# A change to a kernel

A Trainium2 kernel in Tile for eight cores. Each change is traced through the code before it is run; then its result is given, and at the end why.

## The inputs

From the reference program:

~~~python
kernel_name = 'mk_seq_postln_d1_jaxref_r4_43dfb8'
~~~

The reference program's inputs, by name, type and shape, before any split over the cores:

~~~text
L0_attn_x: bfloat16 [8, 1024, 256]
L0_attn_Wq: bfloat16 [256, 1024]
L0_attn_bq: bfloat16 [1024]
L0_attn_Wk: bfloat16 [256, 1024]
L0_attn_bk: bfloat16 [1024]
L0_attn_Wv: bfloat16 [256, 1024]
L0_attn_bv: bfloat16 [1024]
L0_attn_Wo: bfloat16 [1024, 256]
L0_attn_bo: bfloat16 [256]
L0_ffn_in_proj_w: bfloat16 [768, 256]
L0_ffn_in_proj_b: bfloat16 [768]
L0_ffn_out_proj_w: bfloat16 [256, 256]
L0_ffn_out_proj_b: bfloat16 [256]
L0_ffn_ln1_g: bfloat16 [256]
L0_ffn_ln1_b: bfloat16 [256]
L0_ffn_ln2_g: bfloat16 [256]
L0_ffn_ln2_b: bfloat16 [256]
L0_ffn_wg: bfloat16 [256, 8]
L0_ffn_w1: bfloat16 [8, 256, 1024]
L0_ffn_b1: bfloat16 [8, 1024]
L0_ffn_w2: bfloat16 [8, 1024, 256]
L0_ffn_b2: bfloat16 [8, 256]
~~~

## The kernel

This version passes the check below. Parts that the changes do not touch are left out, as marked.

~~~python
import ml_dtypes
import numpy as np
import concourse.bass as bass
from concourse import mybir
from concourse.kernels.custom_comms.operand import DstId, remote_transfer
from concourse.libnrt import PhysicalAddress, get_dma_mask_from_physical, logical_to_physical_core_id
BF = mybir.dt.bfloat16
F32 = mybir.dt.float32
I16 = mybir.dt.int16
ALU = mybir.AluOpType
AF = mybir.ActivationFunctionType
AX = mybir.AxisListType
NT = 8
GROUPS = [list(range(8))]
MESH = ("core_a", "core_b", "hbm")
MASK_LAG, RED_LAG = 3, 6
UNITS = [[(0, 0)], [(1, 0), (7, 56)], [(2, 0), (6, 48)], [(3, 0), (5, 40)], [(4, 0)]]
def input_shard_spec():
    return {
        "L0_attn_x": (None, MESH, None),
        "L0_ffn_w1": (MESH, None, None),
        "L0_ffn_b1": (MESH, None),
        "L0_ffn_w2": (MESH, None, None),
        "L0_ffn_b2": (MESH, None),
    }
def to_root(arm):
    first = arm.logical - arm.logical % 8
    phys = [logical_to_physical_core_id(first + r, arm.node_id_4, trn_type="TRN2") for r in range(8)]
    return arm.logical % 8, phys[0], [get_dma_mask_from_physical(p, phys[0]) for p in phys]
def _constants():
    p = np.arange(128)
# ... lines 32 to 45 left out
    c["iota8"] = np.tile(np.arange(8.0), (128, 1))
# ... lines 47 to 49 left out
    small["cmask"] = np.tile((np.arange(8)[None, :] < np.arange(8)[:, None]).reshape(1, 64), (8, 1))
    f = lambda d: {k: np.ascontiguousarray(np.asarray(v, dtype=np.float32)) for k, v in d.items()}
    return f(c), f(small)
def kernel(tc, ins, outs):
    nc = tc.nc
    out = outs[0]
    x_in = ins["L0_attn_x"]
    big, small = _constants()
    from contextlib import ExitStack
    es = ExitStack()
    with es:
        cst = es.enter_context(tc.sbuf_pool(name="cst", bufs=1))
        wk = es.enter_context(tc.sbuf_pool(name="wk", bufs=1))
        wpool = es.enter_context(tc.sbuf_pool(name="wpool", bufs=13))
        xpool = es.enter_context(tc.sbuf_pool(name="xpool", bufs=6))
        opool = es.enter_context(tc.sbuf_pool(name="opool", bufs=2))
        wk2 = es.enter_context(tc.sbuf_pool(name="wk2", bufs=2))
        ps_s = es.enter_context(tc.psum_pool(name="ps_s", bufs=2))
        ps_r = es.enter_context(tc.psum_pool(name="ps_r", bufs=1))
        ps_m = es.enter_context(tc.psum_pool(name="ps_m", bufs=2))
        def bass_split(v, o):
            return bass.AP(tensor=v.tensor, offset=v.offset, ap=[list(v.ap[0]), list(v.ap[1]), [o, 2], [1, 8]])
        live = [0]
        def acquire():
            while live[0] >= 2:
                yield 1
            live[0] += 1
        def release():
            live[0] -= 1
        def misc(shape, dtype, name):
            return ps_m.tile(shape, dtype, name=name, tag="misc")
# ... lines 81 to 84 left out
        W = cat.shape[1]
        ctab = nc.inline_tensor(np.ascontiguousarray(cat.astype(bf)), name="ctab")
        cbf = cst.tile([128, W], BF, name="cbf")
# ... lines 88 to 94 left out
        seg = cst.tile([128, 2, 512], BF, name="seg")
# ... lines 96 to 99 left out
        cf = cst.tile([128, 145], F32, name="cf")
        identf, iota8, nhalf, vonef = cf[:, 0:128], cf[:, 128:136], cf[:, 136:137], cf[:, 137:145]
        stab = nc.inline_tensor(np.concatenate([small["ltl"], small["ltd"], small["cmask"]], axis=1), name="stab")
        sm = cst.tile([8, 320], F32, name="sm")
        x1_all = cst.tile([128, NT, 256], BF, name="x1_all")
        y1_all = cst.tile([128, NT, 256], BF, name="y1_all")
        moe_all = cst.tile([128, NT, 256], BF, name="moe_all")
        scr = [t[:].rearrange("p j d -> p (j d)") for t in (x1_all, y1_all, moe_all)]
        XT = {}
        def load_x(j):
            XT[j] = xpool.tile([128, 256], BF, name="xt")
            for z in range(2):
                nc.sync.dma_start(XT[j][z * 64:(z + 1) * 64], x_in[z * 4:(z + 1) * 4].rearrange("l (n j) d -> j l n d", j=NT)[j])
        wq_p = cst.tile([128, 2, 1024], BF, name="wq_p")
        wk_p = cst.tile([128, 2, 1024], BF, name="wk_p")
        wv_p = cst.tile([128, 2, 1024], BF, name="wv_p")
        bqk = cst.tile([128, 2, 1024], BF, name="bqk")
# ... lines 117 to 123 left out
        bvr = wk.tile([8, 16, 8], BF, name="bvr")
        nc.sync.dma_start(bvr[:], ins["L0_attn_bv"][:].rearrange("(h b k) -> b h k", b=8, k=8))
        nc.sync.dma_start(cf[:], ftab[:, :])
        KBb = cst.tile([128, 2, 8, 2, 4, 8, 16], BF, name="KBb")
        KB = [KBb[:, i] for i in range(2)]
        QB = [cst.tile([128, 8, 2, 4, 64], BF, name=f"QB{i}") for i in range(2)]
        VB = [cst.tile([128, 8, 4, 2, 64], BF, name=f"VB{i}") for i in range(2)]
        kslot = wk.tile([128, 8, 16], BF, name="kslot")
        def init_blocks(i, eng):
            eng.memset(QB[i][:], 0.0)
            eng.memset(VB[i][:], 0.0)
            if i == 0:
                eng.tensor_copy(kslot[:], cs["kneg"].rearrange("p (h u) -> p h u", u=1).to_broadcast([128, 8, 16]))
            eng.tensor_copy(KB[i].rearrange("p g c a h e -> p (g c a) (h e)"),
                            kslot[:].rearrange("p (o h) e -> p o (h e)", o=1).to_broadcast([128, 64, 128]))
            eng.tensor_copy(VB[i][:].rearrange("p b g c m -> p (b g c) m")[:, :, 0:8],
                            cs["vone"].rearrange("p (o h) -> p o h", o=1).to_broadcast([128, 64, 8]))
# ... lines 141 to 146 left out
        bv_t = cst.tile([128, 8], BF, name="bv_t")
# ... lines 148 to 150 left out
        def late_inputs():
# ... lines 152 to 158 left out
            bqk2b = wk.tile([128, 4], BF, name="bqk2b")
# ... lines 160 to 165 left out
            wg_b = wk.tile([128, 2, 8], BF, name="wg_b")
# ... lines 167 to 172 left out
        wo_t = cst.tile([128, 8, 256], BF, name="wo_t")
        bias_rows = cst.tile([128, 3, 256], BF, name="bias_rows")
        bqk2 = cst.tile([128, 4], F32, name="bqk2")
        gb = cst.tile([128, 4, 256], BF, name="gb")
        wg_f = cst.tile([128, 2, 8], F32, name="wg_f")
        qz = [cst.tile([128, 4, 128], BF, name=f"qz{i}") for i in range(2)]
        vxs = [cst.tile([128, 4, 65], BF, name=f"vx{i}") for i in range(2)]
        oh_all = cst.tile([128, NT, 8], BF, name="oh_all")
        ohsum = cst.tile([128, NT + 1, 8], BF, name="ohsum")
        Ks = [nc.dram_tensor(f"Ks{j}", [8, 128, 128], BF) for j in range(NT)]
        Qs = [nc.dram_tensor(f"Qs{j}", [16, 128, 128], BF) for j in range(NT)]
        OHD = [nc.dram_tensor(f"OHD{j}", [8, 128], BF) for j in range(NT)]
        ND = [nc.dram_tensor(f"ND{j}", [16, 128, 128], BF) for j in range(NT)]
        w12_all = cst.tile([128, 8, 512], BF, name="w12_all")
        bb8 = cst.tile([8, 256], BF, name="bb8")
        def expert_weights():
            w1s = scr[0].rearrange("p (a f) -> p a f", a=2)
            nc.gpsimd.dma_start(w1s, ins["L0_ffn_w1"][0].rearrange("(a p) f -> p a f", p=128))
            w2s = scr[1].rearrange("p (a f) -> p a f", a=8)
            nc.gpsimd.dma_start(w2s, ins["L0_ffn_w2"][0].rearrange("(a p) f -> p a f", p=128))
            b1s = wk.tile([128, 8], BF, name="b1s")
            with nc.allow_non_contiguous_dma(reason="bias permutes"):
                nc.sync.dma_start(b1s[:], ins["L0_ffn_b1"][0].rearrange("(a p) -> p a", p=128))
            b2s = wk.tile([1, 256], BF, name="b2s")
            nc.sync.dma_start(b2s[:], ins["L0_ffn_b2"][:, :])
            w1T = scr[2].rearrange("p (a f) -> p a f", a=8)
            for q in range(4):
                pt = misc([128, 2, 2, 128], BF, "pt")
                for f in range(2):
                    for a in range(2):
                        nc.tensor.transpose(pt[:, f, a], w1s[:, a, (q * 2 + f) * 128:(q * 2 + f + 1) * 128], ident)
                nc.vector.tensor_copy(w1T[:, q * 2:q * 2 + 2], pt[:].rearrange("p f a d -> p f (a d)"))
            mine = wk.tile([128, 512], BF, name="mine")
            pw = misc([128, 2, 256], F32, "pw")
            for a in range(2):
                for f in range(8):
                    nc.tensor.matmul(pw[:, a], lhsT=w1T[:, f, a * 128:(a + 1) * 128], rhs=w2s[:, f], start=f == 0, stop=f == 7)
            nc.vector.tensor_copy(mine[:], pw[:].rearrange("p a d -> p (a d)"))
            pb = misc([1, 256], F32, "pb")
            for f in range(8):
                nc.tensor.matmul(pb[:], lhsT=b1s[:, f:f + 1], rhs=w2s[:, f], start=f == 0, stop=f == 7)
            bbm = wk.tile([1, 256], BF, name="bbm")
            nc.vector.tensor_tensor(out=bbm[:], in0=pb[:], in1=b2s[:], op=ALU.add)
            bb_all = wk.tile([1, 8, 256], BF, name="bb_all", tag="s4k")
            with tc.collective(replica_groups=GROUPS, shared_outs=[w12_all[:], bb_all[:]], sems=2) as cc:
                s0, s1 = cc.sems
                cc.remote_dma_broadcast_einops(w12_all[:], mine[:], remote_sem=s0, repeat="R p f -> S p R f")
                cc.remote_dma_broadcast_einops(bb_all[:], bbm[:], remote_sem=s1, repeat="R p f -> S p R f")
                cc.wait_inc(s0, 16, acquire=[w12_all[:]])
                cc.wait_inc(s1, 16, acquire=[bb_all[:]])
            bbd = nc.dram_tensor("bbd", [8, 256], BF)
            nc.sync.dma_start(bbd[:, :].rearrange("(o e) f -> o e f", o=1), bb_all[:])
            nc.sync.dma_start(bb8[:], bbd[:, :])
        winT = cst.tile([128, 2, 768], BF, name="winT")
        woutT = cst.tile([128, 2, 256], BF, name="woutT")
        def proj_weights():
            wi = wk.tile([128, 6, 256], BF, name="wi", tag="s4k")
            nc.gpsimd.dma_start(wi[:], ins["L0_ffn_in_proj_w"][:, :].rearrange("(a p) f -> p a f", p=128))
            for h in range(3):
                pt = misc([128, 2, 2, 128], BF, "pt")
                for a in range(2):
                    for d in range(2):
                        nc.tensor.transpose(pt[:, d, a], wi[:, h * 2 + a, d * 128:(d + 1) * 128], ident)
                nc.vector.tensor_scalar(out=winT[:, :, h * 256:(h + 1) * 256], in0=pt[:].rearrange("p d a f -> p d (a f)"),
                                        scalar1=0.125 if h == 0 else 1.0, scalar2=None, op0=ALU.mult)
            wo2 = wk.tile([128, 2, 256], BF, name="wo2", tag="t1")
            nc.gpsimd.dma_start(wo2[:], ins["L0_ffn_out_proj_w"][:, :].rearrange("(a p) f -> p a f", p=128))
            pt = misc([128, 2, 2, 128], BF, "pt")
            for a in range(2):
                for d in range(2):
                    nc.tensor.transpose(pt[:, d, a], wo2[:, a, d * 128:(d + 1) * 128], ident)
            nc.vector.tensor_copy(woutT[:], pt[:].rearrange("p d a f -> p d (a f)"))
        def transposed(src, name):
            yield from acquire()
            pt = misc([128, 2, 128], BF, name + "_pt")
            for a in range(2):
                nc.tensor.transpose(pt[:, a], src[:, a * 128:(a + 1) * 128], ident)
            yield 1
            t = (wk2 if name == "xT" else wk).tile([128, 2, 128], BF, name=name + "_T", tag=name + "_T")
            nc.vector.tensor_copy(t[:], pt[:])
            release()
            yield 2
            return t
        VT = {}
        def proj(xT, wt, ch):
            pp = misc([128, 512], F32, "pp")
            for a in range(2):
                nc.tensor.matmul(pp[:], lhsT=xT[:, a], rhs=wt[:, a, ch * 512:(ch + 1) * 512], start=a == 0, stop=a == 1)
            return pp
        def proj_evac(pp, which, dst, c):
            nc.vector.tensor_tensor(
                out=dst[:, 0:1024].rearrange("p (h c q) -> p h c q", h=8, c=2)[:, :, c],
                in0=pp[:].rearrange("p (h q) -> p h q", h=8),
                in1=bqk[:, which, c * 512:(c + 1) * 512].rearrange("p (h q) -> p h q", h=8), op=ALU.add)
        def stage_a(j):
            xT = yield from transposed(XT[j][:], "xT")
            kn = wk.tile([128, 1024], BF, name="kn")
            qm = wk.tile([128, 2048], BF, name="qm")
            kp = wk.tile([128, 1024], BF, name="kp", tag="kp")
            for c in range(2):
                yield from acquire()
                pp = proj(xT, wk_p, c)
                yield 1
                proj_evac(pp, 1, kn, c)
                release()
                yield 1
            (nc.scalar.copy if j == 0 else nc.gpsimd.tensor_copy)(
                kp[:].rearrange("p (s k b) -> p s b k", k=8, b=2), kn[:].rearrange("p (s b k) -> p s b k", k=8, b=2))
            nc.sync.dma_start(Ks[j][:, :, :].rearrange("h t e -> t h e"), kp[:].rearrange("t (h e) -> t h e", h=8))
            pmns = [wk.tile([128, 512], BF, name=f"pmn{i}") for i in range(2)]
            for c in range(2):
                yield from acquire()
                pp = proj(xT, wq_p, c)
                hs = slice(c * 512, (c + 1) * 512)
                nc.vector.tensor_tensor_scan(out=qm[:, 1024 + c * 512:1536 + c * 512], data0=seg[:, 0], data1=kn[:, hs], initial=-1e30, op0=ALU.add, op1=ALU.max)
                yield 1
                proj_evac(pp, 0, qm, c)
                release()
                yield 1
                nc.vector.tensor_tensor_scan(out=pmns[c][:], data0=seg[:, 1], data1=kn[:, hs], initial=1e30, op0=ALU.add, op1=ALU.min)
                yield 1
            for c in range(2):
                hs = slice(c * 512, (c + 1) * 512)
                pmx, pmn = qm[:, 1024 + c * 512:1536 + c * 512], pmns[c]
                nc.vector.tensor_tensor(out=pmx, in0=pmx, in1=qm[:, hs], op=ALU.mult)
                nc.vector.tensor_tensor(out=pmn[:], in0=pmn[:], in1=qm[:, hs], op=ALU.mult)
                nc.vector.tensor_tensor(out=pmx, in0=pmx, in1=pmn[:], op=ALU.max)
                yield 1
            nc.sync.dma_start(Qs[j][:, :, :].rearrange("h t e -> t h e"), qm[:].rearrange("t (h e) -> t h e", h=16))
            vt = wk2.tile([128, 2, 8, 8, 8], BF, name="vt")
            for bh in range(2):
                yield from acquire()
                pv = misc([128, 4, 128], F32, "pv")
                for b4 in range(4):
                    kb = bh * 4 + b4
                    for a in range(2):
                        nc.tensor.matmul(pv[:, b4], lhsT=wv_p[:, a, kb * 128:(kb + 1) * 128], rhs=xT[:, a], start=a == 0, stop=a == 1)
                yield 1
                for hf in range(2):
                    nc.vector.tensor_tensor(
                        out=vt[:, hf, bh * 4:bh * 4 + 4],
                        in0=pv[:].rearrange("p b (l g) -> p b g l", l=8)[:, :, hf * 8:hf * 8 + 8],
                        in1=bv_t[:, bh * 4:bh * 4 + 4].rearrange("p (b o u) -> p b o u", o=1, u=1).to_broadcast([128, 4, 8, 8]), op=ALU.add)
                release()
                VT[j] = vt
                yield 1
        def load_half(j, hf):
            i = (2 * j + hf) % 2
            kbv = KB[i].rearrange("(p x h) g c a e f -> x h p (g c a) e f", p=8, x=2)
            for h in range(8):
                nc.sync.dma_start(kbv[0, h][:, :, h, :],
                                  Ks[j][h].rearrange("(l g) (a e) -> l g a e", l=8, e=16)[:, hf * 8:hf * 8 + 8].rearrange("l g a e -> l (g a) e"))
            qeng = nc.scalar if j == 0 and hf == 0 else nc.sync
            for l in range(8):
                qeng.dma_start(QB[i][l * 16:(l + 1) * 16].rearrange("p g c t q -> p (g c) t q")[:, :, l % 4, :],
                               Qs[j][:, l * 16 + hf * 8:l * 16 + hf * 8 + 8, :].rearrange("h g (c q) -> h (g c) q", c=2))
        def build_v(j, hf, sc):
            vt = VT[j]
            for h in range(8):
                yield
                nc.gpsimd.tensor_scalar(
                    out=VB[sc][:].rearrange("p b g c m -> p b (g c) m")[:, :, :, 8 + h * 4:12 + h * 4],
                    in0=vt[:, hf, :, sc * 4:sc * 4 + 4].rearrange("p b g (c t) -> p b (g c) t", c=2),
                    scalar1=vonef[:, h:h + 1], scalar2=None, op0=ALU.mult)
        def score_buf(i, sc, u, hf):
            g0 = sc * 4
            wd = 64 if u < 4 else 32
            ps = ps_s.tile([128, 2, 512], F32, name="ps")
            for gg in range(2 if u < 4 else 4):
                g = g0 + hf * 2 + gg
                for kb, o in UNITS[u]:
# ... lines 344 to 351 left out
            w = wpool.tile([128, 2, 512], BF, name="w")
            nc.scalar.activation(w[:], ps[:], AF.Exp)
            return w
        def mask_buf(u, w):
            wd = 64 if u < 4 else 32
            v = w[:].rearrange("p r (t q) -> p (r t) q", q=wd)
            o = UNITS[u][-1][1]
            if o == 0:
                v = v[:, :, 0:8]
                m = cs["mmask"].rearrange("p (o q) -> p o q", o=1).to_broadcast([128, 1024 // wd, 8])
            else:
                v = bass_split(v, o)
                m = cs["mmask"].rearrange("p (o u q) -> p o u q", o=1, u=1).to_broadcast([128, 1024 // wd, 2, 8])
            nc.vector.tensor_tensor(out=v, in0=v, in1=m, op=ALU.min)
        def reduce_part(pr, sc, gp, u, wt):
            wd = 64 if u < 4 else 32
            for gg in range(2):
                g4 = gp * 2 + gg
                gi = gg if u < 4 else g4
                for kb, o in UNITS[u]:
                    n = 64 - 8 * kb
                    for c in range(2):
                        for r in range(2):
                            rhs = wt[r * 64:(r + 1) * 64, c, gi * 4 * wd:(gi + 1) * 4 * wd].rearrange("p (t q) -> p t q", t=4)[:, :, o:o + n]
                            nc.tensor.matmul(
                                pr[c * 64:(c + 1) * 64, r, gg * 256:(gg + 1) * 256].rearrange("p (t q) -> p t q", t=4)[:, :, 8 * kb:64],
                                lhsT=VB[sc][r * 64:(r + 1) * 64, kb, g4, c, :],
                                rhs=rhs, start=kb == 0 and gg == 0, stop=kb in (4, 7), skip_group_check=True, tile_position=(r * 64, c * 64))
        def evac(pr, sc, gp, o_t):
            ev = nc.scalar.copy if gp else nc.vector.tensor_copy
            gl = sc * 4 + gp * 2
            ev(o_t[:, :, gl:gl + 2].rearrange("p t g r q -> p r g t q"), pr[:].rearrange("p r (g t q) -> p r g t q", g=2, t=4))
        def reduce_super(sc, wl, o_t):
            pr = ps_r.tile([128, 2, 512], F32, name="pr")
# ... lines 386 to 395 left out
            pr = ps_r.tile([128, 2, 512], F32, name="pr")
# ... lines 397 to 404 left out
        def store_half(j, hf, o_t):
            o_f = o_t[:].rearrange("p t g r q -> p t (g r q)")
            nv = ND[j][:, :, :].rearrange("h (l g) e -> h l (g e)", l=8)[:, :, hf * 1024:(hf + 1) * 1024]
            for c in range(2):
                eng = nc.scalar if c and j == NT - 1 and hf == 1 else nc.sync
                eng.dma_start(nv[8:16, c * 4:c * 4 + 4], o_f[c * 64:c * 64 + 8])
                for t in range(4):
                    eng.dma_start(nv[0:8, c * 4 + t], o_f[c * 64 + 8 + t:c * 64 + 40 + t:4, t])
        def ln_stats(src, name):
            st = wk2.tile([128, 6], F32, name=name + "_st", tag="ln_st")
            nc.vector.bn_stats(st[:], src)
            mv = wk2.tile([128, 2], F32, name=name + "_mv", tag="ln_mv")
            nc.vector.bn_aggr(mv[:], st[:])
            rs = wk2.tile([128, 1], F32, name=name + "_rs", tag="ln_rs")
            nc.gpsimd.tensor_scalar(out=rs[:], in0=mv[:, 1:2], scalar1=1e-5, scalar2=None, op0=ALU.add)
            nc.gpsimd.tensor_tensor(out=rs[:], in0=rs[:], in1=nhalf, op=ALU.pow)
            return mv, rs
        def ln_apply(dst, src, mv, rs):
            nc.vector.tensor_scalar(out=dst, in0=src, scalar1=mv[:, 0:1], scalar2=rs[:], op0=ALU.subtract, op1=ALU.mult)
        def stage_b(j):
            nd = wk.tile([128, 16, 128], BF, name="nd")
            nc.sync.dma_start(nd[:], ND[j][:, :, :].rearrange("h t e -> t h e"))
            yield 8
            den, at = nd[:, 8:16], nd[:, 0:8]
            rc = wk.tile([128, 8, 128], BF, name="rc", tag="s2kb")
            tn = wk.tile([128, 8, 128], BF, name="tn", tag="kp")
            nc.vector.tensor_scalar(out=rc[:].bitcast(I16), in0=den.bitcast(I16), scalar1=-1.0, scalar2=float(0x7EF3), op0=ALU.mult, op1=ALU.add)
            for it in range(2):
                nc.vector.tensor_tensor(out=tn[:], in0=den, in1=rc[:], op=ALU.mult)
                yield 1
                nc.vector.tensor_scalar(out=tn[:], in0=tn[:], scalar1=-1.0, scalar2=2.0, op0=ALU.mult, op1=ALU.add)
                nc.vector.tensor_tensor(out=rc[:], in0=rc[:], in1=tn[:], op=ALU.mult)
                yield 1
            nc.vector.tensor_tensor(out=at, in0=at, in1=rc[:], op=ALU.mult)
            yield 3
            yield from acquire()
            pt = misc([128, 8, 128], BF, "at_pt")
            for h in range(8):
                nc.tensor.transpose(pt[:, h], at[:, h], ident)
            yield 1
            atT = wk.tile([128, 8, 128], BF, name="atT", tag="s2kb")
            nc.vector.tensor_copy(atT[:], pt[:])
            release()
            yield 2
            yield from acquire()
            po = misc([128, 256], F32, "po")
            for h in range(8):
                nc.tensor.matmul(po[:], lhsT=atT[:, h], rhs=wo_t[:, h], start=h == 0, stop=False)
            nc.tensor.matmul(po[:], lhsT=cs["row0"], rhs=bias_rows[:, 0], start=False, stop=True)
            yield 2
            t1 = wk.tile([128, 256], F32, name="t1")
            nc.vector.tensor_tensor(out=t1[:], in0=po[:], in1=XT[j][:], op=ALU.add)
            release()
            mv, rs = ln_stats(t1[:], "ln0")
            yield 4
            x1f = wk.tile([128, 256], F32, name="x1f")
            ln_apply(x1f[:], t1[:], mv, rs)
            nc.vector.tensor_copy(x1_all[:, j], x1f[:])
            yield 2
            x1T = yield from transposed(x1_all[:, j], "x1T")
            yield from acquire()
            pq = misc([128, 4, 128], F32, "pq")
            pqk = [pq[:, 0:2], pq[:, 2:4]]
            for z in range(2):
                for pr_ in range(2):
                    for a in range(2):
                        nc.tensor.matmul(pqk[z][:, pr_], lhsT=winT[:, a, z * 256 + pr_ * 128:z * 256 + (pr_ + 1) * 128], rhs=x1T[:, a], start=a == 0, stop=a == 1)
            yield 1
            qzt = qz[j % 2]
            bq = bqk2[:].rearrange("p (z r o) -> p z r o", z=2, o=1)
            for par in range(2):
                hs = slice(par * 64, par * 64 + 64)
                nc.vector.tensor_tensor(out=qzt[hs].rearrange("p (r e) t -> p r e t", e=2)[:, :, par], in0=pqk[0][hs],
                                        in1=bq[hs, 0].to_broadcast([64, 2, 128]), op=ALU.add)
            kx = wk.tile([128, 2, 128], BF, name="kx")
            nc.vector.tensor_tensor(out=kx[:], in0=pqk[1], in1=bq[:, 1].to_broadcast([128, 2, 128]), op=ALU.add)
            release()
            yield 2
            vx = vxs[j % 2]
            yield from acquire()
            pv = misc([128, 256], F32, "pv2")
            for a in range(2):
                nc.tensor.matmul(pv[:], lhsT=x1T[:, a], rhs=winT[:, a, 512:768], start=a == 0, stop=False)
            nc.tensor.matmul(pv[:], lhsT=cs["row0"], rhs=bias_rows[:, 1], start=False, stop=True)
            yield 1
            nc.vector.tensor_copy(vx[:, :, 0:64], pv[:].rearrange("p (h q) -> p h q", h=4))
            release()
            yield from acquire()
            pS = misc([128, 4, 128], F32, "pS")
            nc.tensor.matmul(pS[:], lhsT=ident, rhs=cs["amask"].rearrange("p (o i) -> p o i", o=1).to_broadcast([128, 4, 128]), start=True, stop=False, skip_group_check=True)
            for h in range(4):
                nc.tensor.matmul(pS[:, h], lhsT=qzt[:, h], rhs=kx[:, h // 2], start=False, stop=True, skip_group_check=True)
            yield 1
            rm = wk2.tile([128, 4], F32, name="rm")
            nc.vector.reduce_max(rm[:], pS[:], axis=AX.X)
            ms = wk.tile([128, 4, 128], F32, name="ms", tag="s2kb")
# ... lines 501 to 503 left out
            pe = wk.tile([128, 4, 128], BF, name="pe")
            nc.scalar.activation(pe[:], ms[:], AF.Exp)
            yield 2
            yield from acquire()
            pt = misc([128, 4, 128], BF, "pe_pt")
            for h in range(4):
                nc.tensor.transpose(pt[:, h], pe[:, h], ident)
            yield 1
            peT = wk.tile([128, 4, 128], BF, name="peT")
            nc.vector.tensor_copy(peT[:], pt[:])
            release()
            yield 3
            yield from acquire()
            pa = misc([128, 4, 65], F32, "pa")
            for h in range(4):
                nc.tensor.matmul(pa[:, h], lhsT=peT[:, h], rhs=vx[:, h], start=True, stop=True)
            yield 1
            ri = wk2.tile([128, 4], F32, name="ri")
            nc.vector.reciprocal(ri[:], pa[:, :, 64])
            ob = wk.tile([128, 256], BF, name="ob")
            nc.vector.tensor_tensor(out=ob[:].rearrange("p (h q) -> p h q", h=4), in0=pa[:, :, 0:64],
                                    in1=ri[:].rearrange("p (h o) -> p h o", o=1).to_broadcast([128, 4, 64]), op=ALU.mult)
            release()
            yield 3
            oT = yield from transposed(ob[:], "oT")
            yield from acquire()
            pj = misc([128, 256], F32, "pj")
            for a in range(2):
                nc.tensor.matmul(pj[:], lhsT=oT[:, a], rhs=woutT[:, a], start=a == 0, stop=False)
            nc.tensor.matmul(pj[:], lhsT=cs["row0"], rhs=bias_rows[:, 2], start=False, stop=True)
            yield 1
            t2 = wk.tile([128, 256], F32, name="t2")
            nc.vector.tensor_tensor(out=t2[:], in0=pj[:], in1=x1f[:], op=ALU.add)
            release()
            mv, rs = ln_stats(t2[:], "ln1")
            yield 4
            y1f = wk.tile([128, 256], F32, name="y1f")
            nc.vector.scalar_tensor_tensor(out=t2[:], in0=t2[:], scalar=mv[:, 0:1], in1=gb[:, 0], op0=ALU.subtract, op1=ALU.mult)
            nc.vector.scalar_tensor_tensor(out=y1f[:], in0=t2[:], scalar=rs[:], in1=gb[:, 1], op0=ALU.mult, op1=ALU.add)
            nc.gpsimd.tensor_copy(y1_all[:, j], y1f[:])
            yield 3
            yield from acquire()
            pt = misc([128, 2, 128], F32, "y1_pt")
            for a in range(2):
                nc.tensor.transpose(pt[:, a], y1f[:, a * 128:(a + 1) * 128], identf)
            yield 1
            y1T = wk.tile([128, 2, 128], F32, name="y1T")
            nc.vector.tensor_copy(y1T[:], pt[:])
            release()
            y1Tb = wk.tile([128, 2, 128], BF, name="y1Tb")
            nc.gpsimd.tensor_copy(y1Tb[:], y1T[:])
            yield 3
            yield from acquire()
            pg = misc([128, 8], F32, "pg")
            for a in range(2):
                nc.tensor.matmul(pg[:], lhsT=y1T[:, a], rhs=wg_f[:, a], start=a == 0, stop=a == 1)
            yield 2
            lg = wk2.tile([128, 8], F32, name="lg")
            nc.vector.tensor_copy(lg[:], pg[:])
            release()
            mx = wk2.tile([128, 8], F32, name="mx")
            ix = wk2.tile([128, 8], mybir.dt.uint32, name="ix")
            nc.vector.max(mx[:], lg[:])
            nc.vector.max_index(out=ix[:], in_max=mx[:], in_values=lg[:])
            ixf = wk2.tile([128, 1], F32, name="ixf")
            nc.vector.tensor_copy(ixf[:], ix[:, 0:1])
            oh = oh_all[:, j]
            nc.vector.tensor_scalar(out=oh, in0=iota8, scalar1=ixf[:], scalar2=None, op0=ALU.is_equal)
            nc.vector.tensor_tensor(out=ohsum[:, j + 1], in0=ohsum[:, j], in1=oh, op=ALU.add)
            ls = wk2.tile([128, 8], F32, name="ls")
            nc.vector.tensor_scalar(out=ls[:], in0=lg[:], scalar1=mx[:, 0:1], scalar2=None, op0=ALU.subtract)
            yield 2
            ex = wk2.tile([128, 8], F32, name="ex")
            gs = wk2.tile([128, 1], F32, name="gs")
            nc.scalar.activation(ex[:], ls[:], AF.Exp, accum_out=gs[:])
            yield from acquire()
            pt = misc([8, 128], BF, "oh_pt")
            nc.tensor.transpose(pt[:], oh, ident)
            if j == NT - 1:
                yield from acquire()
                cap_counts()
            yield 2 if j < NT - 1 else 0
            ohT = wk.tile([8, 128], BF, name="ohT")
            nc.vector.tensor_copy(ohT[:], pt[:])
            release()
            gate = wk2.tile([128, 1], F32, name="gate")
            ym = wk.tile([128, 2, 8, 128], BF, name="ym", tag="s4k")
            if j < NT - 2:
                nc.vector.reciprocal(gate[:], gs[:])
                mb = wk.tile([128, 8, 128], BF, name="mb", tag="s2k")
                nc.sync.dma_start(OHD[j][:, :], ohT[:])
                nc.sync.dma_start(mb[:], OHD[j][:, :].rearrange("(o e) t -> o e t", o=1).to_broadcast([128, 8, 128]))
                yield 10
                for a in range(2):
                    nc.vector.tensor_tensor(out=ym[:, a], in0=mb[:], in1=y1Tb[:, a].rearrange("p (o t) -> p o t", o=1).to_broadcast([128, 8, 128]), op=ALU.mult)
                    yield 1
                yield 3
            else:
                om = wk.tile([8, 8, 128], BF, name="om", tag="s2k")
# ... lines 603 to 607 left out
                for eh in range(2):
                    yield from acquire()
                    pb = misc([128, 4, 128], F32, "pbc")
                    nc.tensor.matmul(pb[:], lhsT=ones8[:], rhs=om[:, eh * 4:eh * 4 + 4], start=True, stop=True)
# ... lines 612 to 614 left out
                    release()
                    if j == NT - 1 and eh == 0:
                        cap_sums()
                yield 1
            if j == NT - 1:
                yield from acquire()
                cap_keep()
            yield from acquire()
            py = misc([128, 256], F32, "py")
            for e in range(8):
                for a in range(2):
                    nc.tensor.matmul(py[:], lhsT=ym[:, a, e], rhs=w12_all[:, e, a * 256:(a + 1) * 256], start=e == 0 and a == 0, stop=False)
                if e == 3:
                    yield 1
            nc.tensor.matmul(py[:], lhsT=ohT[:], rhs=bb8[:], start=False, stop=True)
            yield 2
            if j < NT - 1:
                nc.vector.tensor_scalar(out=moe_all[:, j], in0=py[:], scalar1=gate[:], scalar2=None, op0=ALU.mult)
                release()
                done_b.add(j)
            else:
                fin["py"], fin["gate"] = py, gate
        for _ in stage_a(0):
            pass
        load_half(0, 0)
        for j in range(1, 3):
            load_x(j)
# ... lines 642 to 645 left out
        cmask = wk.tile([8, 8], F32, name="cmask_t")
        nc.vector.tensor_copy(cmask[:], sm[:, bass.ds(256 + pid * 8, 8)])
        ones8 = wk.tile([8, 128], BF, name="ones8")
        nc.gpsimd.memset(ones8[:], 1.0)
        done_b, fin = set(), {}
        sta, stb = [], []
        red, vq, masks = [], [], []
        slot = [0]
        def at_slot(t, gen):
            while slot[0] < t:
                yield
            yield from gen
        def advance(q):
            while q:
                if next(q[0], "end") == "end":
                    q.pop(0)
                    continue
                return
        def flush_masks(keep):
            while len(masks) > keep:
                mask_buf(*masks.pop(0))
        def step(lst, slow=0):
            for it in list(lst):
                while it[1] <= slot[0]:
                    d = next(it[0], "end")
                    if d == "end":
                        lst.remove(it)
                        break
                    it[1] = slot[0] + (1 if slot[0] > 36 * (NT - 1) + 4 else max(d, slow))
        def pump():
            slot[0] += 1
            advance(red)
            advance(vq)
            step(stb)
            step(sta, 2)
        def finish(j, hf, o_t):
            store_half(j, hf, o_t)
            if hf == 1 and j < NT - 1:
                stb.append([stage_b(j), slot[0] + 4])
            yield
        def main_loop():
# ... lines 687 to 691 left out
            for j in range(NT):
                for hf in range(2):
                    i = (2 * j + hf) % 2
                    o_t = opool.tile([128, 4, 8, 2, 64], BF, name="o_t")
                    for sc in range(2):
                        wl = []
                        for n, (u, gp) in enumerate([(0, 0), (1, 0), (2, 0), (3, 0), (4, 0), (0, 1), (1, 1), (2, 1), (3, 1)]):
# ... lines 699 to 701 left out
                            flush_masks(MASK_LAG)
                            if n == 0 and sc == 0 and hf == 0:
                                if 3 <= j + 2 < NT:
                                    load_x(j + 2)
                                if j == 0:
                                    sta.append([stage_a(1), slot[0] + 1])
                                load_half(j, 1)
                            if n == 3 and sc == 0 and hf == 1 and j + 1 < NT:
                                while sta:
                                    sta[0][1] = 0
                                    step(sta)
                                load_half(j + 1, 0)
                                if j + 2 < NT:
                                    sta.append([stage_a(j + 2), slot[0] + 2])
                            if n == 6 and 1 <= k and k + 1 < len(nxt):
                                vq.append(build_v(*nxt[k + 1]))
                            if n == 0:
                                red.append(at_slot(slot[0] + 3 + RED_LAG, reduce_super(sc, wl, o_t)))
                            pump()
                        k += 1
                    red.append(finish(j, hf, o_t))
            flush_masks(0)
            while red:
                advance(red)
        call = wk.tile([8, 8, 8], F32, name="call")
        ta = wk.tile([8, 2, 8], F32, name="ta")
        keep = wk.tile([128, 2, NT], F32, name="keep")
        PIECES = [(0, 2), (2, 4), (4, 6), (6, 8)]
# ... lines 730 to 733 left out
        def cap_counts():
            pc = misc([8, 8], F32, "pc")
            nc.tensor.matmul(pc[:], lhsT=cs["sell"], rhs=ohsum[:, NT], start=True, stop=True)
            cnt = wk.tile([8, 8], F32, name="cnt")
            nc.vector.tensor_copy(cnt[:], pc[:])
            release()
            cc = fin["cc"]
            cc.remote_dma_broadcast_einops(call[:], cnt[:], remote_sem=cc.sems[0], repeat="R p f -> S p R f")
            cc.wait_inc(cc.sems[0], 16, acquire=[call[:]])
        def cap_sums():
            nc.vector.reduce_sum(ta[:, 0], call[:].rearrange("p r e -> p e r"), axis=AX.X)
            cm2 = wk.tile([8, 8, 8], F32, name="cm2")
            nc.vector.tensor_tensor(out=cm2[:], in0=call[:], in1=cmask[:].rearrange("p (r o) -> p r o", o=1).to_broadcast([8, 8, 8]), op=ALU.mult)
            nc.vector.reduce_sum(ta[:, 1], cm2[:].rearrange("p r e -> p e r"), axis=AX.X)
        def cap_keep():
# ... lines 749 to 752 left out
            bse = wk.tile([128, 8], F32, name="bse")
            nc.vector.tensor_copy(bse[:], pbase[:])
            release()
            ob = wk.tile([128, NT, 8], F32, name="ohbase")
            nc.vector.tensor_tensor(out=ob[:], in0=ohsum[:, 0:NT], in1=bse[:].rearrange("p (o e) -> p o e", o=1).to_broadcast([128, NT, 8]), op=ALU.add)
            nc.vector.tensor_tensor(out=ob[:], in0=ob[:], in1=oh_all[:], op=ALU.mult)
            loc = wk.tile([128, NT], F32, name="loc")
            nc.vector.reduce_sum(loc[:], ob[:], axis=AX.X)
            nc.vector.tensor_scalar(out=keep[:, 0], in0=loc[:], scalar1=1024.0, scalar2=None, op0=ALU.is_lt)
            nc.vector.tensor_scalar(out=keep[:, 1], in0=loc[:], scalar1=1024.0, scalar2=None, op0=ALU.is_ge)
        def bc(ap, w):
            return ap.rearrange("p (o d) -> p o d", o=1).to_broadcast([128, w, 256])
        def rstd(mv, w, name):
            rs = wk2.tile([128, 4], F32, name=name, tag="f_rs")
            nb = wk2.tile([128, 4], F32, name=name + "n", tag="f_nb")
            nc.gpsimd.tensor_scalar(out=rs[:, 0:w], in0=mv[:, 0:w, 1], scalar1=1e-5, scalar2=None, op0=ALU.add)
            nc.gpsimd.tensor_tensor(out=rs[:, 0:w], in0=rs[:, 0:w], in1=nhalf.to_broadcast([128, w]), op=ALU.pow)
            nc.gpsimd.tensor_scalar(out=nb[:, 0:w], in0=mv[:, 0:w, 0], scalar1=-1.0, scalar2=None, op0=ALU.mult)
            nc.gpsimd.tensor_tensor(out=nb[:, 0:w], in0=nb[:, 0:w], in1=rs[:, 0:w], op=ALU.mult)
            return rs, nb
        def both_ends(a, b):
            w = b - a
            for j in range(a, b):
                while j not in done_b:
                    yield
            u1, u0, x1, y1 = moe_all[:, a:b], drop[:, a:b], x1_all[:, a:b], y1_all[:, a:b]
            nc.vector.tensor_tensor(out=u1, in0=u1, in1=y1, op=ALU.add)
            nc.vector.tensor_tensor(out=xb[:, a:b], in0=x1, in1=bc(gb[:, 3], w), op=ALU.add)
            yield
            for src, name in (((u1, y1), "f2"), ((u1, u0), "f3")):
                st = wk2.tile([128, 4, 6], F32, name=name + "_st", tag="f_st")
                mv = wk2.tile([128, 4, 2], F32, name=name + "_mv", tag="f_mv")
# ... lines 785 to 802 left out
        def choose(j):
            nc.scalar.activation(drop[:, j], drop[:, j], AF.Copy, scale=keep[:, 1, j:j + 1])
            nc.vector.scalar_tensor_tensor(out=x1_all[:, j], in0=moe_all[:, j], scalar=keep[:, 0, j:j + 1], in1=drop[:, j], op0=ALU.mult, op1=ALU.add)
        def gather(z):
            a, b = PIECES[z]
            cc = fin["cc"]
            src = x1_all[:, a:b].rearrange("p j d -> p (j d)")
            for arm in tc.SwitchCoreId([mybir.EngineType.Pool], n=512):
                rank, root, masks = to_root(arm)
                pa = PhysicalAddress.from_phys(root)
                cc.remote_dma_fused([remote_transfer(dst_ids=[DstId(rid=pa.rid, pnc=pa.pnc)], dma_engine_mask=masks[rank],
                                                     remote_sem=cc.sems[1 + z].sem, src=src, dst=every[:, z, rank])])
                if rank == 0:
                    cc.wait_inc(cc.sems[1 + z], sum(bin(m).count("1") for m in masks), acquire=[every[:, z]])
        def last_tile():
            j = NT - 1
            py, gate = fin["py"], fin["gate"]
            u = wk.tile([128, 256], F32, name="uf", tag="t2")
            v = wk.tile([128, 256], F32, name="vf", tag="t1")
            gk = wk2.tile([128, 1], F32, name="gk")
# ... lines 823 to 864 left out
        def store(z):
            for l in range(8):
                eng = nc.sync if l % 2 else nc.scalar
                eng.dma_start(out[l].rearrange("(r n z f) d -> z n r (f d)", n=16, r=8, z=4)[z], every[l * 16:(l + 1) * 16, z])
# ... lines 869 to 876 left out
~~~

## The check

Each version is built for the chip and then run in the instruction-level simulator with its race detector on. The run must end, and the outputs must be finite and agree with the reference within bounds. A version can fail by a data race, a semaphore race, a deadlock, NaN or inf, wrong values, a read of memory that it has not written, or a refusal by the build. The simulator fills memory that was never written with NaN and refuses most reads of bytes that still belong to an earlier tile. Tile gives a tile its slot at its first write; tiles of one tag take their slots in the order in which the code first writes them, while other ready work may be reordered; a deadlock over slots is found when the kernel is built.

## Change 1, to the kernel above

~~~diff
--- before.py
+++ after.py
@@ -593,7 +593,7 @@
                 mb = wk.tile([128, 8, 128], BF, name="mb", tag="s2k")
                 nc.sync.dma_start(OHD[j][:, :], ohT[:])
                 nc.sync.dma_start(mb[:], OHD[j][:, :].rearrange("(o e) t -> o e t", o=1).to_broadcast([128, 8, 128]))
-                yield 10
+                yield 8
                 for a in range(2):
                     nc.vector.tensor_tensor(out=ym[:, a], in0=mb[:], in1=y1Tb[:, a].rearrange("p (o t) -> p o t", o=1).to_broadcast([128, 8, 128]), op=ALU.mult)
                     yield 1
@@ -664,20 +664,21 @@
         def flush_masks(keep):
             while len(masks) > keep:
                 mask_buf(*masks.pop(0))
-        def step(lst, slow=0):
+        def step(lst, budget=99, slow=0):
             for it in list(lst):
-                while it[1] <= slot[0]:
+                while it[1] <= slot[0] and budget > 0:
                     d = next(it[0], "end")
                     if d == "end":
                         lst.remove(it)
                         break
-                    it[1] = slot[0] + (1 if slot[0] > 36 * (NT - 1) + 4 else max(d, slow))
+                    budget -= 1
+                    it[1] = slot[0] + max(d, slow)
+            return budget
         def pump():
             slot[0] += 1
             advance(red)
             advance(vq)
-            step(stb)
-            step(sta, 2)
+            step(sta, step(stb, 2 + slot[0] % 2), 2)
         def finish(j, hf, o_t):
             store_half(j, hf, o_t)
             if hf == 1 and j < NT - 1:
~~~

### Trace

1. Hunks in order.
   - Hunk 1: in `stage_b`, for `j < NT - 2`, `yield 10` becomes `yield 8`, between the DMA that fills `mb` (tag "s2k") and the multiplies into `ym` (tag "s4k").
   - Hunk 2: `step` gains `budget=99` ahead of `slow`, stops when it is spent, returns what is left, and loses the rule of one slot per step above slot 36*7+4 = 256.
   - Hunk 3: `pump` becomes `step(sta, step(stb, 2 + slot[0] % 2), 2)`. No tile, shape, semaphore, bank or index is edited; only the order in which Python emits instructions moves.

2. Hunk 1. The chain is ohT -> `OHD[j]` -> `mb` -> `tensor_tensor(... in0=mb[:] ...)`. The number is a count of slots to the emitter, not a wait on the chip. The Trainium skill says that a DMA which reads what an earlier DMA wrote needs the earlier completion semaphore; here both are traced accesses of a DRAM tensor and of a tile, and Tile generates those semaphores from its access history. Emitting the multiply two slots sooner can stall VectorE longer but cannot let it read early. Closed by the RAW edge on `mb`.

3. Calls. `pump` passes list, budget, slow in the new order: `step(stb, 2 or 3)`, then the remainder with `slow=2`. The one other printed call, `step(sta)` in the flush, takes `budget=99, slow=0`. A remainder of 0 makes the `while` false and `sta` simply waits. Calls in the omitted ending cannot be checked; one with `step(lst)` alone would still fit.

4. What `step` does with the yielded value. Every yield of `stage_a` and `stage_b` in the printed lines is a number, so `max(d, slow)` is defined. `yield 2 if j < NT - 1 else 0` gives 0 only for the last tile, and `finish` appends to `stb` only tiles with `j < NT - 1`. No spin results.

5. Can the budget starve a holder of a "misc" slot? `acquire` spins with `yield 1` while `live[0] >= 2`, and each poll costs budget. Take two older `stage_b` blocked, a third holding one slot and `stage_a` holding one. At an even slot the budget 2 goes on two polls; at an odd slot the budget 3 reaches the third, which steps towards its release. If `stage_b` generators hold both slots, the oldest are served first. With at most about three `stage_b` alive, the odd slots always reach a holder in `stb`. When at most two `stb` entries are due, the odd slot leaves one step for `sta`. So delays arise, but no permanent stall inside `pump`.

6. The flush is different: `while sta: sta[0][1] = 0; step(sta)` advances only `sta`. If both live slots belong to `stage_b` generators and `stage_a` still needs an `acquire`, this loop never ends. Does the budget lead there? The flush for j comes at slot 36j + 18 + 3: 21, 57, 93, ..., 237 for j = 6. At j = 0, `stage_a(1)` began at slot 1 and is about half done; `stb` is empty, so nobody else holds a slot.

7. Middle trip. `stage_a(j + 2)` is appended at S = 36j + 21 with `S + 2`. With slow 2 its nexts fall at S+2 (transpose), S+6 and S+10 (kn), S+14 and S+20 (qm), S+30 and S+34 (the two `pv` acquires), with the last release at S+36, the next flush slot. With no delay, nothing at the flush needs an `acquire`. A delay of three slots or more leaves the second `pv` acquire for the flush.

8. Who holds slots then? The yields of `stage_b` sum to roughly 81 slots, apart from omitted lines 501-503. The start of `stage_b(j-1)` follows the last `reduce_super`, whose yields are partly left out; `at_slot` adds 9 slots and about nine trips follow, then `slot[0] + 4`, giving about 36j + 14. At the flush the phases are about 7, 43 and 79. Phase 7 lies before `at_pt` and holds nothing. Phase 43 is in the `yield 3` after `pa` is released, before `oT`. Phase 79 may hold `py`. So about one slot is held and `stage_a` can take the other. Small shifts could put the second one on `pa` or `oT_pt`, each held for one slot, but a hang needs both holds and a late `stage_a` together.

9. Load on the budget. A `stage_b` makes about 45 nexts in 81 slots, or 0.55 per slot; with 2.25 alive that is about 1.25, plus 0.5 for `stage_a`: 1.75 against a mean of 2.5. `stage_a` slips by a few slots, not by tens. The hang of step 6 is possible yet not shown by the printed numbers.

10. Tile order for bufs=1 tags. `stb` is served oldest first, so an older tile's uses are emitted ahead. Phase margins at a spacing of 36: "s2kb" has `ms(j)` ending near 36 and `rc(j+1)` starting at 44; `x1f(j)` is last read at 50 and `x1f(j+1)` is written near 60; `nd(j)` ends at 15 and `nd(j+1)` comes at 36. Slips of a few slots stay inside these. Even if `ms(j)` came between `rc(j+1)` and its last read, `rc(j+1)` needs nothing from `ms(j)`, so it can finish. "kp" is shared by `kp` and `tn`; neither's consumer depends on the other.

11. "misc" has two buffers and `live` counts to two. A third tile is still emitted only after `release()`, which follows the evacuation in the text. Unchanged by the budget.

12. `VT`. `wk2` gives `vt` two buffers. `build_v(j,1,1)` is queued at n == 6 in the earlier half super-step, about slot 36j + 24, and runs one head per pump, ending near 36j + 33. `vt(j+2)` is first written at about 36j + 51, and the budget can only make it later. `VT[j+1]` is set before `build_v(j+1,...)` because the flush at n == 3 of hf = 1 completes `stage_a(j+1)`. `load_half(j + 1, 0)` follows the same flush, so the `Ks`/`Qs` writes are traced first.

13. `xpool` has 6 buffers; XT[6] loads at j = 4, slot 144, when `stage_b(0)` passed its read of `XT[0]` near slot 70. `qz` and `vxs` alternate by j % 2, 72 slots apart. `ohsum[:, j + 1]` needs `ohsum[:, j]` emitted first; the older generator is ahead by some 36 slots. All close.

14. The tail. Without the speed rule, `stage_b(5)` and `stage_b(6)` are emitted over more slots past 256. `done_b` gates `both_ends` (`while j not in done_b: yield`), so later work waits for them. The loop that drains `stb` lies in the omitted ending and cannot be judged. For the last tile, `oh_pt` plus `cap_counts` need two slots; `stage_b(6)`, if alive, holds at most one at a time and, being first in `stb`, releases it.

15. Weighing: every data dependence remains traced, and no race or stale read follows from the diff. The riskiest place is the flush loop with `stb` holding both "misc" slots; the line that closes it is the slow-2 schedule, which puts the last `acquire` at S+34, with only about one `stage_b` holder at S+36. The forecast is a pass, with a hang in the flush as the remaining risk.

Verdict before the run: it passes the check (chance of passing: 75 in 100).

### Result

The version deadlocked.

~~~text
concourse.bass_interp.DeadlockException: Deadlock detected!
Tile ms_12174 (needed by I-12175, InstTensorTensor from kernel.py::501) is waiting for a slot of tag 's2kb' of pool 'wk' (bufs=1); all of that tag's slots are held by rc_12144.
If the tiles on a line above must be live at the same time, raise bufs= for their tag or give some of them another tag.
Core 0, ins I-12176, InstTensorTensor from kernel.py::780 deadlocked waiting for instruction I-12175, InstTensorTensor from kernel.py::501 to start in instruction I-12176
Core 0, ins I-12177, InstTensorTensor from kernel.py::781 deadlocked waiting for instruction I-12176, InstTensorTensor from kernel.py::780 to start in instruction I-12177
Core 0, ins I-12178, InstTensorTensor from kernel.py::438 deadlocked waiting for instruction I-12177, InstTensorTensor from kernel.py::781 to start in instruction I-12178
Core 0, ins I-12180, InstActivation from kernel.py::505 deadlocked waiting for instruction I-12175, InstTensorTensor from kernel.py::501 to complete in instruction I-12180
Core 0, ins I-12183, InstBNStats from kernel.py::787 deadlocked waiting for instruction I-12176, InstTensorTensor from kernel.py::780 to complete in instruction I-12183
Core 0, ins I-12183, InstBNStats from kernel.py::787 deadlocked waiting for instruction I-12178, InstTensorTensor from kernel.py::438 to start in instruction I-12183
Core 0, ins I-12184, InstBNStats from kernel.py::787 deadlocked waiting for instruction I-12176, InstTensorTensor from kernel.py::780 to complete in instruction I-12184
Core 0, ins I-12184, InstBNStats from kernel.py::787 deadlocked waiting for instruction I-12183, InstBNStats from kernel.py::787 to start in instruction I-12184
Core 0, ins I-12186, InstMatmult from kernel.py::443 deadlocked waiting for instruction I-12178, InstTensorTensor from kernel.py::438 to complete in instruction I-12186
Core 0, ins I-12187, InstMatmult from kernels/tile_own
~~~

## Trying a fix

At line 501 `ms_12174` needs the one 's2kb' slot, held by `rc_12144`. I-12178, line 438, is a later tile's last read of `rc`; it stands behind I-12175 (501) and `both_ends` (780, 781) in VectorE's in-order queue. So the slot is never freed. Counted from a generator's start, `ms` is written at slot 34 and `rc` lives from 8 to 12. The dropped rule made each step cost one slot past 256, bringing `ms` to the 17th step. `stage_b(6)` starts near 266: its `ms` slides from about 283 to 300, where `stage_b(7)`, likely started near 288 by left-out lines, holds `rc`. A repair must finish `ms` first; restoring the tail rate does so without SBUF, and the budget stays. The output's last line is cut.

~~~diff
--- before.py
+++ after.py
@@ -673,5 +673,5 @@
                         break
                     budget -= 1
-                    it[1] = slot[0] + max(d, slow)
+                    it[1] = slot[0] + (1 if slot[0] > 36 * (NT - 1) + 4 else max(d, slow))
             return budget
         def pump():
~~~

`stage_b(6)` again reaches `ms` near slot 283, before the last tile's `rc`. The budget of 2 or 3 stays and serves older generators first; with `stage_b(4)` still alive it can cost `stage_b(6)` about three steps, within the margin. No buffer grows. Remaining risks are a left-out ending that leans on the exact old order, and another single-buffer tag shifted by the budget. A pass is the likelier outcome. Chance of passing: 80 in 100.

The patched version passed the check.

The run confirms that restoring the one-slot rate past slot 256 cures the fault for the check, though it was not run on a chip. The budget and `yield 8` stay; the slower tail is given up. "A repair must finish `ms` first" is false: a tag of its own for `rc` would also part these two tiles, if SBUF has the room, though that alone need not cure the version, since other one-slot tags could still collide. The start near 266 rests on left-out `reduce_super` lines, and the launch of the last tile near 288 on the left-out ending. `rc` and `ms` still share one slot, parted by pacing alone.

## Why change 1 failed

A first write that waits for a one-slot tag must not stand, on an in-order engine, ahead of the last read that frees the slot. The in-order part comes from `tc.manual_schedule()` in the left-out lines, and the messages show it: I-12176, I-12177 and I-12178 each wait for the VectorE instruction before them to start. `bufs=1` gives the single slot. Before the change, the faster rate past slot 256 kept the older tile's `ms` ahead of the next tile's `rc`.

On a chip. The build stops while the instructions are being ordered, so no program exists and nothing reaches a chip.

The trace in hindsight. Step 10 met the exact place and closed it wrongly: "`rc(j+1)` needs nothing from `ms(j)`, so it can finish." Data dependence was checked, engine order was not. The step gives the same reason for "kp", where it proves no more. Its margin, "`ms(j)` ending near 36 and `rc(j+1)` starting at 44", assumed a spacing of 36 for every pair. After the main loop, `while red: advance(red)` drains without a pump, so the last pair may be only some 22 slots apart; the launch of the last tile is not printed. Step 14 saw the deleted rule and set `stage_b(6)` beside the last tile for "misc" only, never for "s2kb". The patched version puts back that rule alone and passes, so the rule was what kept this pair apart.

Step 9's "about 45 nexts" is more than the printed yields give before any `acquire` polls: 38 for an early tile, summing to 81. Step 15 ranked the flush loop first; the build reached scheduling, which begins only after the code has emitted its instructions, so that loop ended and the hang suspected there did not occur.

To carry over. When a change alters how interleaved generators are paced, recompute for the last pair which first write of a one-slot tag falls between another tile's first write and last read. If that last read stands behind that first write on one in-order engine, or waits through other engines for work that does, independence of data does not prevent the deadlock.
